# A change to a kernel

A Trainium2 kernel in Tile for eight cores. Each change is traced through the code before it is run; then its result is given, and at the end why.

## The inputs

From the reference program:

~~~python
kernel_name = 'mk_seq_preln_d1_jaxref_r8_f32816'
~~~

The reference program's inputs, by name, type and shape, before any split over the cores:

~~~text
L0_attn_x: bfloat16 [2, 1024, 128]
L0_attn_norm_w: bfloat16 [128]
L0_attn_Wq: bfloat16 [128, 128]
L0_attn_Wk: bfloat16 [128, 128]
L0_attn_Wv: bfloat16 [128, 128]
L0_attn_Wqf: bfloat16 [8, 16]
L0_attn_Wkf: bfloat16 [8, 16]
L0_attn_Wout: bfloat16 [256, 128]
L0_ffn_Wgate: bfloat16 [128, 8]
L0_ffn_bgate: bfloat16 [8]
L0_ffn_W1: bfloat16 [8, 128, 256]
L0_ffn_b1: bfloat16 [8, 256]
L0_ffn_W2: bfloat16 [8, 128, 256]
L0_ffn_b2: bfloat16 [8, 256]
L0_ffn_Wg: bfloat16 [8, 256, 256]
L0_ffn_bg: bfloat16 [8, 256]
L0_ffn_Wl: bfloat16 [8, 256, 256]
L0_ffn_bl: bfloat16 [8, 256]
L0_ffn_W3: bfloat16 [8, 256, 128]
L0_ffn_b3: bfloat16 [8, 128]
~~~

## The kernel

This version passes the check below.

~~~python
import numpy as np
import ml_dtypes
import concourse.bass as bass
import concourse.tile as tile
from concourse import mybir
BF = mybir.dt.bfloat16
F32 = mybir.dt.float32
ALU = mybir.AluOpType
ACT = mybir.ActivationFunctionType
AX = mybir.AxisListType
PSUM = bass.MemoryType.PSUM
GROUP = [list(range(8))]
NEG = -1.0e30
PR = mybir.dt.float32r
QK = mybir.dt.float32r
def input_shard_spec() -> dict[str, tuple]:
    return {}
def _consts():
    p = np.arange(128)
    ident = np.eye(128, dtype=np.float32)
    q = p % 64
    kk = p
    ok = (kk[None, :] >= q[:, None]) & (kk[None, :] <= q[:, None] + 64)
    ok_first = ok & ~((p[:, None] < 64) & (kk[None, :] < 64))
    ms = np.where(ok, 0.0, NEG).astype(np.float32)
    ms_first = np.where(ok_first, 0.0, NEG).astype(np.float32)
    bm16 = (p[:, None] // 8 == np.arange(16)[None, :]).astype(np.float32)
    m4 = ((p[:, None] % 32) // 8 == np.arange(4)[None, :]).astype(np.float32)
    common = np.concatenate([ident, ms, ms.T, bm16, m4], axis=1)
    per = []
    for r in range(8):
        first = r % 4 == 0
        w = np.array([1.0 if (s // 4 == r // 4 and s < r) else 0.0 for s in range(8)], np.float32)
        a = ms_first if first else ms
        per.append(np.concatenate([a, a.T, np.broadcast_to(w, (128, 8))], axis=1))
    bf = ml_dtypes.bfloat16
    tri = (p[:, None] <= p[None, :]).astype(np.float32) - 256.0 * ident
    iota = np.broadcast_to(np.arange(-255, 1, dtype=np.float32), (128, 256))
    moe = np.concatenate([tri, iota], axis=1)
    return common.astype(bf), np.stack(per).astype(bf), moe.astype(bf)
def kernel(tc: tile.TileContext, ins: dict, outs: list) -> None:
    nc = tc.nc
    full = lambda t: t[tuple([slice(None)] * len(t.shape))]
    out = full(outs[0]).rearrange("b t d -> (b t) d")
    I = {k.replace("L0_attn_", "").replace("L0_ffn_", ""): full(v) for k, v in ins.items()}
    x = I["x"].rearrange("b t d -> (b t) d")
    common_np, per_np, moe_np = _consts()
    cdram = nc.inline_tensor(common_np, name="cconst")
    mdram = nc.inline_tensor(moe_np, name="mconst")
    pdram = nc.inline_tensor(per_np, name="pconst")
    with (
        tc.sbuf_pool(name="wt", bufs=1) as wp,
        tc.sbuf_pool(name="work", bufs=1) as sp,
        tc.sbuf_pool(name="loop", bufs=3) as lp,
    ):
        warm = wp.tile([128, 512], BF, name="warm")
        nc.vector.memset(warm[:], 0.0)
        pid = nc.sync.partition_id()
        xs = wp.tile([128, 3, 128], BF, name="xs")
        nc.sync.dma_start(out=xs[:, 0:2, :], in_=x[bass.ds(pid * 256, 256), :].rearrange("(c p) d -> p c d", p=128))
        halo = (pid * 4 + 31) % 32
        nc.sync.dma_start(out=xs[0:64, 2, :], in_=x[bass.ds(halo * 64, 64), :])
        wfT = wp.tile([16, 20], BF, name="wfT")
        nc.scalar.dma_start(out=wfT[:, 0:8], in_=I["Wqf"].rearrange("a b -> b a"))
        nc.scalar.dma_start(out=wfT[:, 8:16], in_=I["Wkf"].rearrange("a b -> b a"))
        cst = wp.tile([128, 404], BF, name="cst")
        nc.scalar.dma_start(out=cst[:], in_=cdram[:, :])
        wqkv = wp.tile([128, 3, 128], BF, name="wqkv")
        nc.scalar.dma_start(out=wqkv[:, 0, :], in_=I["Wq"])
        nc.gpsimd.dma_start(out=wqkv[:, 1, :], in_=I["Wk"])
        nc.gpsimd.dma_start(out=wqkv[:, 2, :], in_=I["Wv"])
        nw_b = wp.tile([128, 1], BF, name="nw_b")
        nc.sync.dma_start(out=nw_b[:], in_=I["norm_w"].rearrange("(p o) -> p o", o=1))
        pst = wp.tile([128, 264], BF, name="pst")
        nc.sync.dma_start(out=pst[:], in_=pdram[bass.ds(pid, 1), :, :].rearrange("o p f -> p (o f)"))
        nc.scalar.preload_act_table_set("natural_log_exp_and_others")
        vaug = sp.tile([128, 4, 16, 9], BF, name="vaug")
        nc.gpsimd.memset(vaug[:, :, :, 8:9], 1.0)
        eps5 = wp.tile([128, 1], F32, name="eps5")
        nc.gpsimd.memset(eps5[:], 1e-5)
        ones = wp.tile([128, 128], BF, name="ones")
        nc.gpsimd.memset(ones[:], 1.0)
        eighth = wp.tile([128, 256], BF, name="eighth")
        nc.gpsimd.memset(eighth[:], 0.125)
        cmp_ = sp.tile([128, 2, 64], PR, name="cmp")
        nc.gpsimd.memset(cmp_[:, 1, :].bitcast(F32), 0.0)
        wout = wp.tile([128, 2, 128], BF, name="wout")
        brow = wp.tile([128, 128], BF, name="brow")
        nc.gpsimd.memset(brow[:], 0.0)
        mcst = wp.tile([128, 384], BF, name="mcst")
        b3 = wp.tile([8, 128], BF, name="b3")
        wgate_b = wp.tile([128, 8], BF, name="wgate_b")
        bgate_b = wp.tile([128, 8], BF, name="bgate_b")
        w1 = wp.tile([128, 8, 256], BF, name="w1")
        w2 = wp.tile([128, 8, 256], BF, name="w2")
        wg = wp.tile([128, 8, 2, 256], BF, name="wg")
        wl = wp.tile([128, 8, 2, 256], BF, name="wl")
        w3 = wp.tile([128, 8, 2, 128], BF, name="w3")
        def load_experts(a, b):
            e = slice(a, b)
            return [
                nc.sync.dma_start(out=w2[:, e], in_=I["W2"][e].rearrange("e h f -> h e f")),
                nc.sync.dma_start(out=w1[:, e], in_=I["W1"][e].rearrange("e h f -> h e f")),
                nc.sync.dma_start(out=wg[:, e], in_=I["Wg"][e].rearrange("e (k p) f -> p e k f", p=128)),
                nc.sync.dma_start(out=wl[:, e], in_=I["Wl"][e].rearrange("e (k p) f -> p e k f", p=128)),
                nc.sync.dma_start(out=w3[:, e], in_=I["W3"][e].rearrange("e (k p) f -> p e k f", p=128)),
            ]
        load_experts(0, 2)
        load_experts(2, 4)
        nc.sync.dma_start(out=wout[:], in_=I["Wout"].rearrange("(k p) d -> p k d", p=128))
        nc.sync.dma_start(out=wgate_b[:], in_=I["Wgate"])
        nc.sync.dma_start(out=bgate_b[:], in_=I["bgate"].rearrange("(o e) -> o e", o=1).broadcast_to([128, 8]))
        for n, nm in enumerate(["b2", "bg", "b1", "bl"]):
            nc.sync.dma_start(out=brow[16 * n : 16 * n + 16, :], in_=I[nm].rearrange("e (t f) -> (e t) f", f=128))
        nc.sync.dma_start(out=mcst[:], in_=mdram[:, :])
        nc.sync.dma_start(out=b3[:], in_=I["b3"])
        wpre = sp.tile([128, 8], F32, name="wpre")
        ident = cst[:, 0:128]
        ms1, mt1 = cst[:, 128:256], cst[:, 256:384]
        bm16, m4b = cst[:, 384:400], cst[:, 400:404]
        ms0, mt0, wpre_b = pst[:, 0:128], pst[:, 128:256], pst[:, 256:264]
        msk = [(ms0, mt0), (ms1, mt1)]
        kT = sp.tile([128, 320], BF, name="kT")
        qT = sp.tile([128, 256], BF, name="qT")
        gT = sp.tile([128, 256], BF, name="gT")
        kTm = sp.tile([128, 4, 320], BF, name="kTm")
        gTm = sp.tile([128, 2, 4, 128], BF, name="gTm")
        qTm = sp.tile([128, 4, 256], QK, name="qTm")
        kTf = sp.tile([128, 320], QK, name="kTf")
        qf = sp.tile([128, 5, 256], BF, name="qf")
        base = sp.tile([128, 2, 128], F32, name="base")
        allst = sp.tile([128, 8, 64], PR, name="allst")
        m4 = wp.tile([128, 4], F32, name="m4")
        identf = wp.tile([128, 128], F32, name="identf")
        kf = sp.tile([128, 2, 6, 16, 8], BF, name="kf")
        tmp_s = sp.tile([128, 2, 7, 4, 9], F32, name="tmp_s")
        ktok = sp.tile([128, 2, 16, 12], BF, name="ktok")
        negm = sp.tile([128, 2, 16], BF, name="negm")
        sched = mybir.DependencyInfo(mybir.DependencyClass.NoSync, mybir.DependencyReason.SCHED_ONLY)
        order = {}
        def follow(engine, inst):
            if engine in order:
                tc.add_manual_dep(inst.ins, order[engine].ins.name, sched, reason="program order")
            order[engine] = inst
            return inst
        def mm(*a, **k):
            return follow("pe", nc.tensor.matmul(*a, **k))
        def tp(*a, **k):
            return follow("pe", nc.tensor.transpose(*a, **k))
        def heat(dst, n):
            for _ in range(n):
                mm(dst, warm[:, 0:128], warm[:], start=True, stop=True, skip_group_check=True)
        def spin(dst, n, cols=512):
            for _ in range(n):
                nc.tensor.matmul(dst, warm[:, 0:128], warm[:, 0:cols], start=True, stop=True, skip_group_check=True)
        with tc.tile_pool(name="pp", bufs=1, space=PSUM) as pp:
            for i in range(8):
                if i != 5:
                    pp.tile([128, 512], F32, name=f"pb{i}", tag=f"b{i}")
                else:
                    pw_ = pp.tile([128, 512], F32, name=f"pb{i}", tag=f"b{i}")
            def bank(i, shape, dt=F32):
                return pp.tile(shape, dt, name=f"pb{i}", tag=f"b{i}")
            spin(pw_[:], 9)
            nc.vector.tensor_copy(m4[:], m4b)
            wf_rep = sp.tile([16, 16, 8], BF, name="wf_rep")
            nc.vector.tensor_copy(wf_rep[:], wfT[:, 0:8].unsqueeze(1).broadcast_to([16, 16, 8]))
            nc.vector.tensor_copy(wfT[:, 16:20], wfT[:, 8:12])
            kf_rep = sp.tile([16, 16, 12], BF, name="kf_rep")
            nc.vector.tensor_copy(kf_rep[:], wfT[:, 8:20].unsqueeze(1).broadcast_to([16, 16, 12]))
            nc.gpsimd.tensor_copy(identf[:], ident)
            nw = wp.tile([128, 1], F32, name="nw")
            nc.vector.tensor_copy(nw[:], nw_b[:])
            p = bank(0, [128, 128], BF)
            nc.tensor.transpose(p[:], wqkv[:, 0, :], ident)
            wqT = sp.tile([128, 128], PR, name="wqT")
            nc.scalar.copy(wqT[:], p[:])
            p = bank(1, [128, 192])
            nc.tensor.matmul(p[:], wf_rep[:].rearrange("p a b -> p (a b)"), kf_rep[:].rearrange("p a b -> p (a b)"), start=True, stop=True)
            bd = sp.tile([128, 16, 12], PR, name="bd")
            nc.vector.tensor_tensor(bd[:], p[:].rearrange("p (a b) -> p a b", a=16), bm16.unsqueeze(2).broadcast_to([128, 16, 12]), ALU.mult)
            p = bank(2, [128, 192])
            nc.tensor.matmul(p[:], wqT[:], bd[:].rearrange("p a b -> p (a b)"), start=True, stop=True)
            spin(pw_[:], 4)
            wn = sp.tile([128, 2, 128], PR, name="wn")
            nc.scalar.copy(wn[:], wqkv[:, 0:2, :])
            w12 = sp.tile([128, 320], PR, name="w12")
            nc.gpsimd.tensor_copy(w12[:, 0:192].rearrange("p (a b) -> p a b", a=16)[:, :, 0:8], wqkv[:, 1, :].rearrange("p (a b) -> p a b", a=16))
            nc.gpsimd.tensor_copy(w12[:, 0:192].rearrange("p (a b) -> p a b", a=16)[:, :, 8:12], wqkv[:, 1, :].rearrange("p (a b) -> p a b", a=16)[:, :, 0:4])
            nc.gpsimd.tensor_copy(w12[:, 192:320], wqkv[:, 2, :])
            w6 = sp.tile([128, 5, 16, 8], PR, name="w6")
            pw = p[:].rearrange("p (a b) -> p a b", a=16)
            nc.scalar.copy(w6[:, 0], pw[:, :, 0:8])
            for d in range(1, 5):
                nc.scalar.mul(w6[:, d], pw[:, :, d : d + 8], 0.25 if d == 4 else 0.5)
            st6 = sp.tile([128, 3, 6], F32, name="st6")
            mv = sp.tile([128, 3, 2], F32, name="mv")
            nc.vector.memset(mv[64:128, 2, :], 1.0)
            for c, n in ((0, 128), (1, 128), (2, 64)):
                nc.vector.bn_stats(st6[0:n, c, :], xs[0:n, c, :])
                nc.vector.bn_aggr(mv[0:n, c, :], st6[0:n, c, :])
            rh = sp.tile([128, 3], F32, name="rh")
            nc.vector.tensor_scalar(rh[:], mv[:, :, 1], 1.0 + 1e-6, 1e-11, ALU.mult, ALU.add)
            nc.scalar.activation(rh[:], rh[:], ACT.Ln)
            nc.scalar.activation(rh[:], rh[:], ACT.Exp, scale=-0.5)
            h = sp.tile([128, 3, 128], F32, name="h")
            for c, n in ((0, 128), (1, 128), (2, 64)):
                nc.vector.tensor_scalar(h[0:n, c, :], xs[0:n, c, :], mv[0:n, c, 0:1], rh[0:n, c : c + 1], ALU.subtract, ALU.mult)
            hT = sp.tile([128, 320], PR, name="hT")
            p = bank(4, [128, 320])
            nc.tensor.transpose(p[:, 64:192], h[:, 0, :], identf[:])
            nc.tensor.transpose(p[:, 192:320], h[:, 1, :], identf[:])
            nc.tensor.transpose(p[:, 0:64], h[0:64, 2, :], identf[0:64, 0:64])
            spin(pw_[:], 3)
            nc.vector.tensor_scalar(hT[:], p[:], nw[:], None, ALU.mult)
            ra = sp.tile([128, 2], F32, name="ra")
            nc.scalar.activation(ra[:], mv[:, 0:2, 1], ACT.Ln, bias=eps5[:])
            nc.scalar.activation(ra[:], ra[:], ACT.Exp, scale=-0.5)
            pk = [bank(c, [128, 320]) for c in range(2)]
            for c in range(2):
                nc.tensor.matmul(pk[c][:], hT[:, 64 + 128 * c : 192 + 128 * c], w12[:], start=True, stop=True)
            for c in range(2):
                nc.scalar.copy(ktok[:, c].rearrange("p a b -> p (a b)"), pk[c][:, 0:192])
                nc.scalar.copy(vaug[:, 2 * c + 1, :, 0:8], pk[c][:, 192:320].rearrange("p (a b) -> p a b", a=16))
            pkT = bank(2, [128, 320])
            nc.tensor.matmul(pkT[:], wn[:, 1, :], hT[:], start=True, stop=True)
            pq = bank(4, [128, 256])
            nc.tensor.matmul(pq[:], wn[:, 0, :], hT[:, 64:320], start=True, stop=True)
            pg0 = bank(3, [128, 256])
            nc.tensor.matmul(pg0[:], w6[:, 0].rearrange("p a b -> p (a b)"), hT[:, 64:320], start=True, stop=True)
            nc.vector.tensor_copy(kT[:], pkT[:])
            nc.scalar.copy(qT[:], pq[:])
            nc.scalar.copy(gT[:], pg0[:])
            spin(pw_[:], 4)
            pv = bank(5, [128, 2, 128])
            for c in range(2):
                nc.tensor.matmul(pv[:, c, :], hT[:, 128 * c : 128 * c + 128], w12[:, 192:320], start=True, stop=True)
            m4x = m4[:].unsqueeze(1).unsqueeze(3).broadcast_to([128, 7, 4, 9])
            for c in range(2):
                k0 = ktok[:, c, :, 0:8]
                wrap = bass.AP(k0.tensor, k0.offset, [k0.ap[0], [1, 5], [12, 16], [1, 8]])
                nc.vector.tensor_tensor(kf[:, c, 0:5], k0.unsqueeze(1).broadcast_to([128, 5, 16, 8]), wrap, ALU.mult)
                nc.gpsimd.tensor_copy(kf[:, c, 5], k0)
                pst_ = bank(6 + c, [128, 7, 36])
                for t in (6, 0, 1, 2, 3, 4, 5):
                    for g in range(4):
                        lhs = kf[:, c, t, 4 * g : 4 * g + 4, :].rearrange("p a b -> p (a b)") if t < 6 else ones[:, 32 * g : 32 * g + 32]
                        nc.tensor.matmul(
                            pst_[32 * g : 32 * g + 32, t, :],
                            lhs,
                            vaug[:, 2 * c + 1, 4 * g : 4 * g + 4, :].rearrange("p a b -> p (a b)"),
                            start=True, stop=True, tile_position=(0, 32 * g), skip_group_check=True,
                        )
                if c == 0:
                    for s in range(4):
                        nc.vector.tensor_scalar(kTm[:, s, :], kT[:], m4[:, s : s + 1], None, ALU.mult)
                    t = [bank(2 + g, [128, 4, 128]) for g in range(2)]
                    for gg in range(2):
                        nc.tensor.matmul(t[gg][:], ident, ms0.unsqueeze(1).broadcast_to([128, 4, 128]), start=True, stop=False, skip_group_check=True)
                    for ii in range(2):
                        for gg in range(2):
                            r = 32 * gg
                            s00 = nc.tensor.matmul(t[gg][64 * ii : 64 * ii + 64], qT[r : r + 32, 64 * ii : 64 * ii + 64], kTm[r : r + 32, :, 64 * ii : 64 * ii + 128], start=False, stop=True, tile_position=(r, 64 * ii), skip_group_check=True)
                    for gg in range(2):
                        red = nc.vector.tensor_reduce(negm[:, 0, 4 * gg : 4 * gg + 4], t[gg][:], AX.X, ALU.max, negate=True)
                        if gg:
                            follow("dve", red)
                nc.vector.tensor_tensor(tmp_s[:, c], pst_[:].rearrange("p t (s v) -> p t s v", s=4), m4x, ALU.mult)
            with nc.allow_low_precision(reason="rounded to the matmul operand format"):
                tot = nc.vector.tensor_reduce(cmp_[:, 1, 0:63].rearrange("p (t v) -> p t v", t=7), tmp_s[:].rearrange("p c t s v -> p t v c s"), AX.XY, ALU.add)
            with tc.collective(replica_groups=GROUP, shared_outs=[allst[:]], sems=1) as cc:
                (recv,) = cc.sems
                inc = cc.remote_dma_broadcast_einops(allst[:], cmp_[:, 1, :], remote_sem=recv, repeat="R p f -> S p R f")
                cc.wait_inc(recv, inc, acquire=[allst[:]])
            for c in range(2):
                nc.gpsimd.tensor_tensor(gTm[:, c], gT[:, 128 * c : 128 * c + 128].unsqueeze(1).broadcast_to([128, 4, 128]), m4b.unsqueeze(2).broadcast_to([128, 4, 128]), ALU.mult)
            nc.scalar.copy(kTf[:], pkT[:])
            nc.scalar.copy(vaug[:, 0::2, :, 0:8], pv[:].rearrange("p c (a b) -> p c a b", a=16))
            for s in range(4):
                nc.scalar.mul(qTm[:, s, :], pq[:], m4[:, s : s + 1])
            nc.scalar.activation(qf[:, 0, :], gT[:], ACT.Square, scale=0.5)
            nc.gpsimd.tensor_copy(wpre[:], wpre_b)
            for c in range(2):
                nc.gpsimd.tensor_scalar(base[:, c, :], xs[:, c, :], mv[:, c, 0:1], ra[:, c : c + 1], ALU.subtract, ALU.mult)
            nc.gpsimd.tensor_tensor(base[:], base[:], xs[:, 0:2, :], ALU.add)
        PT = sp.tile([128, 2, 16, 128], BF, name="PT")
        AT = sp.tile([128, 2, 16, 128], BF, name="AT")
        cat = sp.tile([128, 2, 2, 16, 8], BF, name="cat")
        x1 = sp.tile([128, 2, 128], F32, name="x1")
        x1T = sp.tile([128, 256], F32, name="x1T")
        yb = sp.tile([128, 2, 128], BF, name="yb")
        pos = sp.tile([128, 2, 8], F32, name="pos")
        cnt = sp.tile([128, 1], mybir.dt.int32, name="cnt")
        tri, iota1, iota2 = mcst[:, 0:128], mcst[:, 128:256], mcst[:, 256:384]
        pre = sp.tile([128, 63], F32, name="pre")
        pp_ = sp.tile([128, 63], F32, name="prefix")
        wst = sp.tile([128, 8, 63], F32, name="wst")
        mv2 = sp.tile([128, 2, 2], F32, name="mv2")
        st62 = sp.tile([128, 2, 6], F32, name="st62")
        r2 = sp.tile([128, 2], F32, name="r2")
        zz = sp.tile([128, 2, 2, 16], F32, name="zz")
        sx = sp.tile([128, 2, 7, 16, 9], BF, name="sx")
        bmx = bm16.unsqueeze(1).unsqueeze(3).broadcast_to([128, 7, 16, 9])
        wgate = wp.tile([128, 8], F32, name="wgate")
        wgc = wp.tile([128, 8], F32, name="wgc")
        bias = wp.tile([128, 4, 8, 2], F32, name="bias")
        gl = sp.tile([128, 2, 8], F32, name="gl")
        srt = sp.tile([128, 2, 8], F32, name="srt")
        nmid = sp.tile([128, 2], F32, name="nmid")
        sel = sp.tile([128, 2, 8], BF, name="sel")
        comb = sp.tile([128, 2, 8], F32, name="comb")
        combb = sp.tile([128, 2, 8], BF, name="combb")
        combT = sp.tile([8, 256], BF, name="combT")
        with (
            tc.tile_pool(name="pbig", bufs=3, space=PSUM, reuse_waits="tile") as pb,
            tc.tile_pool(name="psm", bufs=2, space=PSUM, reuse_waits="tile") as ps,
        ):
            def scores(c, hf):
                t = pb.tile([128, 2, 512], F32, name="p_s", tag="big")
                for gg in range(2):
                    mm(t[:, gg, :].rearrange("p (s k) -> p s k", s=4), ident, msk[c][0].unsqueeze(1).broadcast_to([128, 4, 128]), start=True, stop=False, skip_group_check=True)
                for ii in range(2):
                    i = 2 * c + ii
                    for gg in range(2):
                        r = 32 * (2 * hf + gg)
                        mm(
                            t[64 * ii : 64 * ii + 64, gg, :].rearrange("p (s k) -> p s k", s=4),
                            qT[r : r + 32, 64 * i : 64 * i + 64],
                            kTm[r : r + 32, :, 64 * i : 64 * i + 128],
                            start=False, stop=True, tile_position=(r, 64 * ii), skip_group_check=True,
                        )
                follow("dve", nc.vector.tensor_reduce(negm[:, c, 8 * hf : 8 * hf + 8], t[:].rearrange("p g (s k) -> p (g s) k", s=4), AX.X, ALU.max, negate=True))
            def linear(c, hf):
                t = pb.tile([128, 2, 512], F32, name="p_l", tag="big")
                for gg in range(2):
                    r = 32 * (2 * hf + gg)
                    mm(
                        t[:, gg, :].rearrange("p (s k) -> p s k", s=4),
                        kT[r : r + 32, 64 + 128 * c : 192 + 128 * c],
                        gTm[r : r + 32, c],
                        start=True, stop=True, tile_position=(r, 0), skip_group_check=True,
                    )
                a = AT[:, c, 8 * hf : 8 * hf + 8, :]
                nc.scalar.activation(a, t[:].rearrange("p g (s k) -> p (g s) k", s=4), ACT.Square, bias=1.0, scale=0.5)
                follow("pool", nc.gpsimd.affine_select(out=a, in_=a, pattern=[[0, 8], [1, 128]], compare_op=ALU.is_ge, fill=0.0, base=0, channel_multiplier=-1))
            def window(c, hf, fused=False):
                t = pb.tile([128, 2, 512], F32, name="p_t", tag="big")
                if fused:
                    nm = lp.tile([128, 8, 128], BF, name="nm")
                    follow("dve", nc.vector.tensor_tensor(nm[:], msk[c][0].unsqueeze(1).broadcast_to([128, 8, 128]), negm[:, c, 8 * hf : 8 * hf + 8].unsqueeze(2).broadcast_to([128, 8, 128]), ALU.add))
                else:
                    for gg in range(2):
                        mm(t[:, gg, :].rearrange("p (s k) -> p s k", s=4), ident, msk[c][1].unsqueeze(1).broadcast_to([128, 4, 128]), start=True, stop=False, skip_group_check=True)
                for ii in range(2):
                    i = 2 * c + ii
                    for gg in range(2):
                        r = 32 * (2 * hf + gg)
                        mm(
                            t[:, gg, :].rearrange("p (s k) -> p s k", s=4)[:, :, 64 * ii : 64 * ii + 64],
                            kTf[r : r + 32, 64 * i : 64 * i + 128],
                            qTm[r : r + 32, :, 64 * i : 64 * i + 64],
                            start=fused and ii == 0, stop=False, tile_position=(r, 0), skip_group_check=True,
                        )
                for gg in range(2):
                    for s in range(4):
                        hd = 8 * hf + 4 * gg + s
                        lhs = nm[:, 4 * gg + s, :] if fused else negm[:, c, hd : hd + 1].broadcast_to([128, 128])
                        mm(t[:, gg, 128 * s : 128 * s + 128], lhs, ident, start=False, stop=True, skip_group_check=True)
                return nc.scalar.activation(PT[:, c, 8 * hf : 8 * hf + 8, :], t[:].rearrange("p g (s k) -> p (g s) k", s=4), ACT.Exp, scale=float(1.0 / np.sqrt(8.0)))
            def lin_values(c):
                t = ps.tile([128, 2, 16, 9], F32, name="p_v", tag="sm")
                for hd in range(16):
                    mm(t[:, 0, hd, :], AT[:, c, hd, :], vaug[:, 2 * c + 1, hd, :], start=hd == 0, stop=False, skip_group_check=True)
                for k in range(7):
                    lhs = qf[:, k, 128 * c : 128 * c + 128] if k < 5 else (gT if k == 5 else eighth)[:, 128 * c : 128 * c + 128]
                    mm(t[:, 0].rearrange("p a b -> p (a b)"), lhs, sx[:, c, k].rearrange("p a b -> p (a b)"), start=False, stop=k == 6, skip_group_check=True)
                return t
            def win_values(t, c, hf, own):
                for hd in range(8 * hf, 8 * hf + 8):
                    for ii in range(2):
                        mm(t[64 * ii : 64 * ii + 64, hd, :], PT[:, c, hd, 64 * ii : 64 * ii + 64], vaug[:, 2 * c + ii, hd, :], start=own and hd == 0, stop=True, tile_position=(0, 64 * ii), skip_group_check=True)
            def dv(inst):
                return follow("dve", inst)
            def den_add(t, c):
                dv(nc.vector.tensor_scalar(zz[:, c, 0], t[:, :, 8], 1e-6, None, ALU.add))
            def den_inv(t, c, half):
                dv(nc.vector.reciprocal(zz[:, c, half], zz[:, c, 0] if half == 0 else t[:, :, 8]))
            def divide(t, c, half):
                dv(nc.vector.tensor_tensor(cat[:, c, half], t[:, :, 0:8], zz[:, c, half].unsqueeze(2).broadcast_to([128, 16, 8]), ALU.mult))
            def weigh_states():
                follow("pool", nc.gpsimd.tensor_tensor(wst[:], allst[:, :, 0:63].bitcast(F32), wpre[:].unsqueeze(2).broadcast_to([128, 8, 63]), ALU.mult))
            def prefix():
                pt = nc.vector.tensor_reduce(pp_[:], wst[:].rearrange("p r f -> p f r"), AX.X, ALU.add)
                follow("dve", pt)
                return pt
            def spread_prefix(pt):
                follow("dve", nc.vector.tensor_tensor(sx[:, 0], pp_[:, 0:63].rearrange("p (t v) -> p t v", t=7).unsqueeze(2).broadcast_to([128, 7, 16, 9]), bmx, ALU.mult))
                follow("dve", nc.vector.tensor_tensor(pre[:], pp_[:, 0:63], cmp_[:, 0, 0:63], ALU.add))
                sx1 = nc.vector.tensor_tensor(sx[:, 1], pre[:].rearrange("p (t v) -> p t v", t=7).unsqueeze(2).broadcast_to([128, 7, 16, 9]), bmx, ALU.mult)
                follow("dve", sx1)
                for d in load_experts(4, 6) + load_experts(6, 8):
                    tc.add_manual_dep(d.ins, pt.ins.name, mybir.DependencyInfo(mybir.DependencyClass.Sync, mybir.DependencyReason.DATA), reason="after the state exchange")
            def own_state():
                with nc.allow_low_precision(reason="rounded to the matmul operand format"):
                    follow("dve", nc.vector.tensor_reduce(cmp_[:, 0, 0:63].rearrange("p (t v) -> p t v", t=7), tmp_s[:, 0].rearrange("p t s v -> p t v s"), AX.X, ALU.add))
            def query_features(a):
                if True:
                    pr = ps.tile([128, 2, 256], F32, name="p_r", tag="sm")
                    for b in range(2):
                        mm(pr[:, b, :], w6[:, 1 + 2 * a + b].rearrange("p a b -> p (a b)"), hT[:, 64:320], start=True, stop=True)
                    follow("dve", nc.vector.tensor_tensor(qf[:, 1 + 2 * a : 3 + 2 * a, :], pr[:], gT[:].unsqueeze(1).broadcast_to([128, 2, 256]), ALU.mult))
            nc.gpsimd.tensor_copy(wgate[:], wgate_b[:])
            linear(0, 0)
            scores(0, 1)
            own_state()
            window(0, 0)
            query_features(0)
            linear(0, 1)
            scores(1, 0)
            query_features(1)
            weigh_states()
            window(0, 1)
            pt = prefix()
            scores(1, 1)
            linear(1, 0)
            spread_prefix(pt)
            window(1, 0)
            linear(1, 1)
            p = ps.tile([128, 8], F32, name="p_wm", tag="sm")
            mm(p[:], ones[:], wgate_b[:], start=True, stop=True)
            follow("dve", nc.vector.scalar_tensor_tensor(wgc[:], p[:], -1.0 / 128, wgate[:], ALU.mult, ALU.add))
            t0 = lin_values(0)
            win_values(t0[:, 1], 0, 0, False)
            win_values(t0[:, 1], 0, 1, False)
            den_add(t0[:, 0], 0)
            den_inv(t0[:, 0], 0, 0)
            den_inv(t0[:, 1], 0, 1)
            divide(t0[:, 0], 0, 0)
            divide(t0[:, 1], 0, 1)
            window(1, 1)
            def concat(c):
                pc = pb.tile([128, 2, 128], BF, name="p_cT", tag="big")
                for k in range(2):
                    tp(pc[:, k, :], cat[:, c, k].rearrange("p a b -> p (a b)"), ident)
                catT = lp.tile([128, 2, 128], BF, name="catT")
                dv(nc.vector.tensor_copy(catT[:], pc[:]))
                return catT
            def project(c, catT, pool, tag):
                po = pool.tile([128, 128], F32, name="p_o", tag=tag)
                for k in range(2):
                    mm(po[:], catT[:, k, :], wout[:, k, :], start=k == 0, stop=k == 1)
                dv(nc.vector.tensor_tensor(x1[:, c, :], po[:], base[:, c, :], ALU.add))
            def stats(c):
                dv(nc.vector.bn_stats(st62[:, c, :], x1[:, c, :]))
            def scale(c):
                dv(nc.vector.bn_aggr(mv2[:, c, :], st62[:, c, :]))
                nc.scalar.activation(r2[:, c : c + 1], mv2[:, c, 1:2], ACT.Ln, bias=eps5[:])
                return nc.scalar.activation(r2[:, c : c + 1], r2[:, c : c + 1], ACT.Exp, scale=-0.5)
            catT0 = concat(0)
            t1 = lin_values(1)
            project(0, catT0, pb, "big")
            tw = pb.tile([128, 16, 9], F32, name="p_w", tag="big")
            win_values(tw[:], 1, 0, True)
            win_values(tw[:], 1, 1, True)
            den_add(t1[:, 0], 1)
            stats(0)
            den_inv(t1[:, 0], 1, 0)
            scale(0)
            divide(t1[:, 0], 1, 0)
            den_inv(tw[:], 1, 1)
            divide(tw[:], 1, 1)
            px = pb.tile([128, 128], F32, name="p_xT", tag="big")
            tp(px[:], x1[:, 0, :], identf[:])
            dv(nc.vector.tensor_copy(x1T[:, 0:128], px[:]))
            catT1 = concat(1)
        fin = sp.tile([128, 256], BF, name="fin")
        P = sp.tile([128, 2, 8, 128], BF, name="P")
        PTb = sp.tile([128, 8, 2, 128], BF, name="PTb")
        xeb = sp.tile([128, 8, 128], BF, name="xeb")
        cs = sp.tile([128, 8], F32, name="cs")
        b3h = wp.tile([8, 128], BF, name="b3h")
        nc.gpsimd.tensor_scalar(b3h[:], b3[:], 0.5, None, ALU.mult)
        with (
            tc.tile_pool(name="pms", bufs=3, space=PSUM, reuse_waits="tile") as pms,
            tc.tile_pool(name="py", bufs=1, space=PSUM, reuse_waits="tile") as py,
            tc.tile_pool(name="pu2", bufs=1, space=PSUM, reuse_waits="tile") as pu2,
            tc.tile_pool(name="pu1", bufs=1, space=PSUM, reuse_waits="tile") as pu1,
            tc.tile_pool(name="pgt", bufs=1, space=PSUM, reuse_waits="tile") as pgt,
            tc.tile_pool(name="pln", bufs=1, space=PSUM, reuse_waits="tile") as pln,
        ):
            chained = [True]
            def em(*a, **k):
                i = nc.tensor.matmul(*a, **k)
                return follow("pe", i) if chained[0] else i
            def et(*a, **k):
                i = nc.tensor.transpose(*a, **k)
                return follow("pe", i) if chained[0] else i
            pacc = py.tile([128, 2, 128], F32, name="p_acc", tag="y")
            hot = pgt.tile([128, 512], F32, name="p_hot", tag="g")
            def residual(c):
                for t in range(2):
                    mm(pacc[64 * c : 64 * c + 64, t, :], identf[:].rearrange("p (h t) -> p t h", t=2)[:, t, :], x1[:, c, :], start=t == 0, stop=False, tile_position=(0, 64 * c), skip_group_check=True)
            def warmer(n):
                for _ in range(n):
                    mm(hot[:, 0:128], warm[:, 0:128], warm[:, 0:128], start=True, stop=True, skip_group_check=True)
            def flip(c):
                p = pms.tile([128, 128], F32, name="p_xT", tag="m")
                tp(p[:], x1[:, c, :], identf[:])
                dv(nc.vector.tensor_copy(x1T[:, 128 * c : 128 * c + 128], p[:]))
            def logits(c):
                p = pms.tile([128, 8], F32, name="p_gate", tag="m")
                mm(p[:], x1T[:, 128 * c : 128 * c + 128], wgc[:], start=True, stop=True)
                return p
            def gate_logits(c, p):
                dv(nc.vector.scalar_tensor_tensor(gl[:, c, :], p[:], r2[:, c : c + 1], bgate_b[:], ALU.mult, ALU.add))
            def gate_sort(c):
                dv(nc.vector.max(srt[:, c, :], gl[:, c, :]))
            def choose(c):
                dv(nc.vector.tensor_scalar(sel[:, c, :], gl[:, c, :], srt[:, c, 1:2], None, ALU.is_ge))
            def normed(c):
                nc.gpsimd.tensor_scalar(yb[:, c, :], x1[:, c, :], mv2[:, c, 0:1], r2[:, c : c + 1], ALU.subtract, ALU.mult)
            def weigh(c):
                nc.gpsimd.tensor_scalar(nmid[:, c : c + 1], srt[:, c, 0:1], srt[:, c, 1:2], -0.5, ALU.add, ALU.mult)
                th = nc.scalar.activation(comb[:, c, :], gl[:, c, :], ACT.Tanh, bias=nmid[:, c : c + 1], scale=1.0)
                tc.add_manual_dep(th.ins, tbl.ins.name, sched, reason="after the table load")
                dv(nc.vector.scalar_tensor_tensor(combb[:, c, :], comb[:, c, :], 1.0, sel[:, c, :], ALU.add, ALU.mult))
            def count(c):
                p = pms.tile([128, 8], F32, name="p_pos", tag="m")
                if c == 1:
                    mm(p[:], ones[:], sel[:, 0, :], start=True, stop=False)
                mm(p[:], tri, sel[:, c, :], start=c == 0, stop=True)
                return p
            def place_list(c, p):
                dv(nc.vector.tensor_copy(pos[:, c, :], p[:]))
            def bias_rows():
                p = pms.tile([8, 2, 128], BF, name="p_cbT", tag="m")
                for c in range(2):
                    et(p[:, c, :], combb[:, c, :], ident)
                nc.vector.tensor_copy(combT[:].rearrange("p (t m) -> p t m", t=2), p[:].rearrange("p c (h t) -> p t (c h)", t=2))
            def bias_rows_mm():
                for c in range(2):
                    em(pacc[:, c, :], combT[:, 128 * c : 128 * c + 128], b3h[:], start=False, stop=False, skip_group_check=True)
            def place(c, iota, es=range(8)):
                for e in es:
                    i = nc.vector.tensor_scalar(P[:, c, e, :], iota, pos[:, c, e : e + 1], None, ALU.is_equal)
                    if chained[0]:
                        dv(i)
            def dispatch(p, h, c):
                for j in range(2):
                    em(p[:, 2 * j : 2 * j + 2, :], yb[:, c, :], P[:, c, 4 * h + 2 * j : 4 * h + 2 * j + 2, :], start=c == 0 and j == 0, stop=c == 1, skip_group_check=True)
                if c == 1:
                    for j in range(2):
                        nc.scalar.copy(xeb[:, 4 * h + 2 * j : 4 * h + 2 * j + 2, :], p[:, 2 * j : 2 * j + 2, :])
            def slot_weights():
                p = pms.tile([128, 8], F32, name="p_cs", tag="m")
                for e in range(8):
                    for c in range(2):
                        em(p[:, e : e + 1], P[:, c, e, :], combb[:, c, e : e + 1], start=e == 0 and c == 0, stop=c == 1, skip_group_check=True)
                nc.vector.tensor_scalar(cs[:], p[:], 0.5, None, ALU.mult)
            def bias_in(p, n, j):
                em(p[:].rearrange("p i t q -> p (i t) q"), brow[:], ident[:, 16 * n + 4 * j : 16 * n + 4 * j + 4].unsqueeze(2).broadcast_to([128, 4, 128]), start=True, stop=False, skip_group_check=True)
            def up(j):
                u2 = pu2.tile([128, 2, 2, 128], F32, name="p_u2", tag="u2")
                u1 = pu1.tile([128, 2, 2, 128], F32, name="p_u1", tag="u1")
                for i in range(2):
                    for t in range(2):
                        em(u2[:, i, t, :], w2[:, 2 * j + i, 128 * t : 128 * t + 128], xeb[:, 2 * j + i, :], start=True, stop=True, skip_group_check=True)
                bias_in(u1, 2, j)
                for i in range(2):
                    for t in range(2):
                        em(u1[:, i, t, :], w1[:, 2 * j + i, 128 * t : 128 * t + 128], xeb[:, 2 * j + i, :], start=False, stop=True, skip_group_check=True)
                t2 = lp.tile([128, 2, 2, 128], BF, name="t2")
                z = lp.tile([128, 2, 2, 128], BF, name="z")
                for i in range(2):
                    for t in range(2):
                        if j < 2 and i:
                            nc.vector.tensor_scalar(t2[:, i, t, :], u2[:, i, t, :], bias[:, 0, 2 * j + i, t : t + 1], None, ALU.add)
                        else:
                            nc.scalar.activation(t2[:, i, t, :], u2[:, i, t, :], ACT.Identity, bias=bias[:, 0, 2 * j + i, t : t + 1])
                for i in range(2):
                    nc.vector.tensor_tensor(z[:, i], u1[:, i], t2[:, i], ALU.mult)
                return z
            def gates(j, z):
                g = pgt.tile([128, 2, 2, 128], F32, name="p_g", tag="g")
                for i in range(2):
                    for t in range(2):
                        for k in range(2):
                            em(g[:, i, t, :], wg[:, 2 * j + i, k, 128 * t : 128 * t + 128], z[:, i, k, :], start=k == 0, stop=k == 1, skip_group_check=True)
                s = lp.tile([128, 2, 2, 128], BF, name="s")
                for i in range(2):
                    for t in range(2):
                        nc.scalar.activation(s[:, i, t, :], g[:, i, t, :], ACT.Silu, bias=bias[:, 1, 2 * j + i, t : t + 1])
                return s
            def lins(j, z, s):
                l = pln.tile([128, 2, 2, 128], F32, name="p_l", tag="l")
                last = j == 3
                if last:
                    bias_in(l, 3, j)
                for i in range(2):
                    for t in range(2):
                        for k in range(2):
                            em(l[:, i, t, :], wl[:, 2 * j + i, k, 128 * t : 128 * t + 128], z[:, i, k, :], start=k == 0 and not last, stop=k == 1, skip_group_check=True)
                o = lp.tile([128, 2, 2, 128], BF, name="o")
                for i in range(2):
                    if last:
                        nc.vector.tensor_tensor(o[:, i], l[:, i], s[:, i], ALU.mult)
                        continue
                    for t in range(2):
                        nc.vector.scalar_tensor_tensor(o[:, i, t, :], l[:, i, t, :], bias[:, 3, 2 * j + i, t : t + 1], s[:, i, t, :], ALU.add, ALU.mult)
                return o
            def back(c):
                p = (pln, pms)[c].tile([128, 8, 128], BF, name="p_PT", tag="lm"[c])
                for e in range(8):
                    et(p[:, e, :], P[:, c, e, :], ident)
                return p
            def back_copy(c, p):
                for h in range(2):
                    (nc.scalar.copy if c and h else nc.vector.tensor_copy)(PTb[:, 4 * h : 4 * h + 4, :, 64 * c : 64 * c + 64], p[:, 4 * h : 4 * h + 4, :].rearrange("p e (h t) -> p e t h", t=2))
            def down(j, o):
                p = pms.tile([128, 2, 128], F32, name="p_ye", tag="m")
                yw = lp.tile([128, 2, 128], BF, name="yw")
                for i in range(2):
                    for k in range(2):
                        em(p[:, i, :], o[:, i, k, :], w3[:, 2 * j + i, k, :], start=k == 0, stop=k == 1, skip_group_check=True)
                nc.vector.tensor_tensor(yw[:], p[:], cs[:, 2 * j : 2 * j + 2].unsqueeze(2).broadcast_to([128, 2, 128]), ALU.mult)
                return yw
            def down_last(j, o):
                yw = lp.tile([128, 2, 128], BF, name="yw")
                ps_ = [pms.tile([128, 128], F32, name="p_ye", tag="m") for _ in range(2)]
                for i in range(2):
                    for k in range(2):
                        em(ps_[i][:], o[:, i, k, :], w3[:, 2 * j + i, k, :], start=k == 0, stop=k == 1, skip_group_check=True)
                    nc.scalar.mul(yw[:, i], ps_[i][:], cs[:, 2 * j + i : 2 * j + i + 1])
                return yw
            def collect(j, yw, last):
                for i in range(2):
                    for t in range(2):
                        em(pacc[:, t, :], PTb[:, 2 * j + i, t, :], yw[:, i, :], start=False, stop=last and i == 1, skip_group_check=True)
            def experts(first):
                iota = iota1 if first else iota2
                if not first:
                    place(0, iota)
                    back_copy(0, back(0))
                    place(1, iota)
                pd = [pms.tile([128, 4, 128], F32, name="p_xe", tag="m") for _ in range(2)]
                for h in range(2):
                    dispatch(pd[h], h, 0)
                for h in range(2):
                    dispatch(pd[h], h, 1)
                if first:
                    bias_rows()
                z = up(0)
                slot_weights()
                if first:
                    heat(hot[:], 2)
                yw = o = None
                for j in range(4):
                    zn = up(j + 1) if j < 3 else None
                    if j > 1:
                        collect(j - 2, yw, False)
                    s = gates(j, z)
                    if j == 0:
                        back_copy(1, back(1))
                    if j > 0:
                        yw = down(j - 1, o)
                    o = lins(j, z, s)
                    if j == 0 and first:
                        bias_rows_mm()
                    z = zn
                collect(2, yw, False)
                yw = down_last(3, o)
                collect(3, yw, True)
            project(1, catT1, pms, "m")
            pg0 = logits(0)
            gate_logits(0, pg0)
            stats(1)
            gate_sort(0)
            last_exp = scale(1)
            tbl = nc.scalar.preload_act_table_set("silu_and_others")
            tc.add_manual_dep(tbl.ins, last_exp.ins.name, sched, reason="table after exp")
            flip(1)
            choose(0)
            normed(0)
            residual(0)
            pp0 = count(0)
            place_list(0, pp0)
            place(0, iota1, range(0, 2))
            pg1 = logits(1)
            gate_logits(1, pg1)
            place(0, iota1, range(2, 3))
            gate_sort(1)
            place(0, iota1, range(3, 4))
            choose(1)
            warmer(6)
            normed(1)
            place(0, iota1, range(4, 7))
            pp1 = count(1)
            place_list(1, pp1)
            place(0, iota1, range(7, 8))
            place(1, iota1)
            p = pms.tile([128, 128], BF, name="p_bias", tag="m")
            tp(p[:], brow[:], ident)
            nc.scalar.copy(bias[:].rearrange("p a b c -> p (a b c)"), p[:, 0:64])
            warmer(3)
            pt0 = back(0)
            residual(1)
            weigh(0)
            weigh(1)
            p = pms.tile([128, 8], F32, name="p_cnt", tag="m")
            for c in range(2):
                em(p[:], ones[:], sel[:, c, :], start=c == 0, stop=c == 1)
            nc.vector.tensor_reduce(cnt[:], p[:], AX.X, ALU.max)
            back_copy(0, pt0)
            experts(True)
            chained[0] = False
            most = nc.values_load(cnt[0:1, 0:1], min_val=0, max_val=256)
            with tc.If(most > 128):
                experts(False)
            nc.vector.tensor_copy(fin[:], pacc[:].rearrange("p a b -> p (a b)"))
        every = sp.tile([128, 8, 256], BF, name="every")
        rows = out.rearrange("(r p c) d -> p r (c d)", p=128, c=2)
        halves = [slice(0, 64), slice(64, 128)]
        with tc.collective(replica_groups=GROUP, shared_outs=[every[:]], sems=2) as cc:
            incs = [cc.remote_dma_broadcast_einops(every[h], fin[h], remote_sem=cc.sems[n], repeat="R p f -> S p R f") for n, h in enumerate(halves)]
            for n, h in enumerate(halves):
                cc.wait_inc(cc.sems[n], incs[n], acquire=[every[h]])
        for n, h in enumerate(halves):
            (nc.sync, nc.scalar)[n].dma_start(out=rows[h], in_=every[h])
~~~

## The check

Each version is built for the chip and then run in the instruction-level simulator with its race detector on. The run must end, and the outputs must be finite and agree with the reference within bounds. A version can fail by a data race, a semaphore race, a deadlock, NaN or inf, wrong values, a read of memory that it has not written, or a refusal by the build. The simulator fills memory that was never written with NaN and refuses most reads of bytes that still belong to an earlier tile. Tile gives a tile its slot at its first write; tiles of one tag take their slots in the order in which the code first writes them, while other ready work may be reordered; a deadlock over slots is found when the kernel is built.

## Change 1, to the kernel above

~~~diff
--- before.py
+++ after.py
@@ -477,6 +477,7 @@
         P = sp.tile([128, 2, 8, 128], BF, name="P")
         PTb = sp.tile([128, 8, 2, 128], BF, name="PTb")
         xeb = sp.tile([128, 8, 128], BF, name="xeb")
+        x1h = sp.tile([128, 2, 2, 128], BF, name="x1h")
         cs = sp.tile([128, 8], F32, name="cs")
         b3h = wp.tile([8, 128], BF, name="b3h")
         nc.gpsimd.tensor_scalar(b3h[:], b3[:], 0.5, None, ALU.mult)
@@ -497,9 +498,14 @@
                 return follow("pe", i) if chained[0] else i
             pacc = py.tile([128, 2, 128], F32, name="p_acc", tag="y")
             hot = pgt.tile([128, 512], F32, name="p_hot", tag="g")
-            def residual(c):
-                for t in range(2):
-                    mm(pacc[64 * c : 64 * c + 64, t, :], identf[:].rearrange("p (h t) -> p t h", t=2)[:, t, :], x1[:, c, :], start=t == 0, stop=False, tile_position=(0, 64 * c), skip_group_check=True)
+            def split(c):
+                nc.gpsimd.tensor_copy(x1h[:, c, 0], x1[:, c, :])
+                nc.gpsimd.tensor_tensor(x1h[:, c, 1], x1[:, c, :], x1h[:, c, 0], ALU.subtract)
+            def residual():
+                for part in range(2):
+                    for t in range(2):
+                        for c in range(2):
+                            em(pacc[64 * c : 64 * c + 64, t, :], ident.rearrange("p (h t) -> p t h", t=2)[:, t, :], x1h[:, c, part], start=part == 0 and t == 0, stop=False, tile_position=(0, 64 * c), skip_group_check=True)
             def warmer(n):
                 for _ in range(n):
                     mm(hot[:, 0:128], warm[:, 0:128], warm[:, 0:128], start=True, stop=True, skip_group_check=True)
@@ -540,10 +546,10 @@
             def bias_rows_mm():
                 for c in range(2):
                     em(pacc[:, c, :], combT[:, 128 * c : 128 * c + 128], b3h[:], start=False, stop=False, skip_group_check=True)
-            def place(c, iota, es=range(8)):
+            def place(c, iota, es=range(8), engine=nc.vector):
                 for e in es:
-                    i = nc.vector.tensor_scalar(P[:, c, e, :], iota, pos[:, c, e : e + 1], None, ALU.is_equal)
-                    if chained[0]:
+                    i = engine.tensor_scalar(P[:, c, e, :], iota, pos[:, c, e : e + 1], None, ALU.is_equal)
+                    if chained[0] and engine is nc.vector:
                         dv(i)
             def dispatch(p, h, c):
                 for j in range(2):
@@ -569,16 +575,10 @@
                 for i in range(2):
                     for t in range(2):
                         em(u1[:, i, t, :], w1[:, 2 * j + i, 128 * t : 128 * t + 128], xeb[:, 2 * j + i, :], start=False, stop=True, skip_group_check=True)
-                t2 = lp.tile([128, 2, 2, 128], BF, name="t2")
                 z = lp.tile([128, 2, 2, 128], BF, name="z")
                 for i in range(2):
                     for t in range(2):
-                        if j < 2 and i:
-                            nc.vector.tensor_scalar(t2[:, i, t, :], u2[:, i, t, :], bias[:, 0, 2 * j + i, t : t + 1], None, ALU.add)
-                        else:
-                            nc.scalar.activation(t2[:, i, t, :], u2[:, i, t, :], ACT.Identity, bias=bias[:, 0, 2 * j + i, t : t + 1])
-                for i in range(2):
-                    nc.vector.tensor_tensor(z[:, i], u1[:, i], t2[:, i], ALU.mult)
+                        nc.vector.scalar_tensor_tensor(z[:, i, t, :], u2[:, i, t, :], bias[:, 0, 2 * j + i, t : t + 1], u1[:, i, t, :], ALU.add, ALU.mult)
                 return z
             def gates(j, z):
                 g = pgt.tile([128, 2, 2, 128], F32, name="p_g", tag="g")
@@ -622,7 +622,8 @@
                 for i in range(2):
                     for k in range(2):
                         em(p[:, i, :], o[:, i, k, :], w3[:, 2 * j + i, k, :], start=k == 0, stop=k == 1, skip_group_check=True)
-                nc.vector.tensor_tensor(yw[:], p[:], cs[:, 2 * j : 2 * j + 2].unsqueeze(2).broadcast_to([128, 2, 128]), ALU.mult)
+                for i in range(2):
+                    nc.scalar.mul(yw[:, i], p[:, i, :], cs[:, 2 * j + i : 2 * j + i + 1])
                 return yw
             def down_last(j, o):
                 yw = lp.tile([128, 2, 128], BF, name="yw")
@@ -652,7 +653,7 @@
                 z = up(0)
                 slot_weights()
                 if first:
-                    heat(hot[:], 2)
+                    residual()
                 yw = o = None
                 for j in range(4):
                     zn = up(j + 1) if j < 3 else None
@@ -679,31 +680,31 @@
             tbl = nc.scalar.preload_act_table_set("silu_and_others")
             tc.add_manual_dep(tbl.ins, last_exp.ins.name, sched, reason="table after exp")
             flip(1)
+            warmer(4)
             choose(0)
             normed(0)
-            residual(0)
+            split(0)
+            pg1 = logits(1)
             pp0 = count(0)
+            gate_logits(1, pg1)
             place_list(0, pp0)
-            place(0, iota1, range(0, 2))
-            pg1 = logits(1)
-            gate_logits(1, pg1)
-            place(0, iota1, range(2, 3))
+            warmer(6)
             gate_sort(1)
-            place(0, iota1, range(3, 4))
+            place(0, iota1, range(0, 1))
             choose(1)
-            warmer(6)
             normed(1)
-            place(0, iota1, range(4, 7))
+            place(0, iota1, range(1, 4))
             pp1 = count(1)
             place_list(1, pp1)
-            place(0, iota1, range(7, 8))
+            place(0, iota1, range(6, 8), nc.gpsimd)
+            place(0, iota1, range(4, 6))
             place(1, iota1)
+            split(1)
             p = pms.tile([128, 128], BF, name="p_bias", tag="m")
             tp(p[:], brow[:], ident)
             nc.scalar.copy(bias[:].rearrange("p a b c -> p (a b c)"), p[:, 0:64])
             warmer(3)
             pt0 = back(0)
-            residual(1)
             weigh(0)
             weigh(1)
             p = pms.tile([128, 8], F32, name="p_cnt", tag="m")
~~~

### Trace

1. The hunks, in order.
 - New SBUF tile `x1h` [128, 2, 2, 128] BF in `sp`.
 - `residual(c)`, F32 through `identf`, becomes `split(c)` on GpSimd plus one `residual()` in bf16, both accumulating in `pacc` (pool `py`, one bank).
 - `place` gains an `engine` argument.
 - `up` drops `t2` and its additions; one VectorE instruction per (i, t) now forms `z` from `u2`, `bias` and `u1`.
 - `down` scales `p_ye` with two `nc.scalar.mul` calls instead of one VectorE multiply.
 - `experts(True)` runs `residual()` where `heat(hot[:], 2)` stood.
 - The routing part is reordered: `logits(1)` precedes `count(0)`, the `warmer` calls move, experts 6 and 7 of `place(0, ...)` go to GpSimd, and `split(1)` follows `place(1, iota1)`.

2. `x1h` takes 2·2·128·2 = 1024 B per partition. The removed `t2` was 2·2·128·2 = 1024 B in a pool with `bufs=3`, so 3072 B go. Space shrinks.

3. Are the bytes of `x1h` written before they are read? `split(c)` writes `x1h[:, c, 0]` by `tensor_copy` from `x1[:, c, :]`, then `x1h[:, c, 1]` by `tensor_tensor(..., ALU.subtract)`. `split(0)` and `split(1)` both stand before `experts(True)`. The subtract reads the high part on the same engine; the Trainium skill (GPSIMD Engine Reference) says that a wait is needed where another core wrote the partition. Here the partitions match, and Tile adds its dependencies in any case. All operands are SBUF, which GpSimd may reach.

4. Does splitting lose precision? The high part carries about 8 significant bits and the low part about 8 more of the remainder. The sum is accurate to roughly 2^-16 relative. The products with identity entries are exact and PSUM adds in fp32. That is no fault.

5. Do the `start` flags of `residual()` clear something live? The trips are part 0, t 0, c 0 (start, partitions 0-63), then c 1 (start, partitions 64-127), then t 1 for both c without start, then part 1 without start.
 The PSUM page says `first_mm` clears the bank over the quadrants written. The c 0 start clears quadrants 0 and 1, and the c 1 start clears quadrants 2 and 3; neither touches the other half.
 The t 1 writes find clear bits and overwrite; all four part 1 writes add. The last trip (part 1, t 1, c 1) adds onto set bits.

6. Is `pacc` written earlier than this start? `bias_rows_mm()` runs in the loop at `j == 0 and first`, after `residual()`, and both use `em`, chained through `follow("pe", ...)`. `collect` begins at j = 2. `experts(False)` does not call `residual()`, so the sum is not cleared. The move closes.

7. Operands of that matmul: `ident.rearrange("p (h t) -> p t h", t=2)[:, t, :]` is [128, 64] bf16 and `x1h[:, c, part]` is [128, 128] bf16. The output is 64 partitions at 64c with `tile_position=(0, 64 * c)`. Shapes and dtypes agree.

8. Does the new order of `pms` (three slots of tag "m") lock? First writes: `p_o` slot 0, `p_gate`(0) slot 1, `p_xT` slot 2, `p_gate`(1) slot 0, `p_pos`(0) slot 1, `p_pos`(1) slot 2, `p_bias` slot 0, `p_cnt` slot 1.
 Slot 0 is freed by the add into `x1[:, 1, :]`, slot 1 by `gate_logits(0)`, slot 2 by the flip copy. The second `p_gate` is freed by `gate_logits(1, pg1)`, which on the VectorE chain precedes `place_list(0, pp0)`, and `p_pos`(0) is freed by the latter.
 On the PE chain `logits(1)` waits only for the flip copy and `count(0)` only for `choose(0)`, both earlier on the VectorE chain. No cycle forms.

9. Are all eight slices of `P[:, 0]` written before `back(0)`? VectorE writes 0, then 1-3, then 4-5; GpSimd writes 6-7 from `iota1` and `pos[:, 0, e : e + 1]`, after `place_list(0, pp0)`. The union is 0..7. Operands and output are SBUF. GpSimd already runs `tensor_scalar` with pointer scalars in `normed`; whether `is_equal` is accepted there the Trainium skill does not say, so nothing rests on it.

10. `hot` is now written only by `warmer` and read by nobody; its slot goes to `p_g` after the last `warmer(3)`. With `heat` gone, no later writer remains. Closed.

11. In `down`, `nc.scalar.mul(yw[:, i], p[:, i, :], cs[...])` reads PSUM on ScalarE with a [128, 1] scale, the form `down_last` uses. `cs` is written by `slot_weights()` before the loop. `collect` waits on `yw`; the slot of `p_ye` is freed by the two reads.

12. The changed line in `up`: `nc.vector.scalar_tensor_tensor(z[:, i, t, :], u2[:, i, t, :], bias[:, 0, 2 * j + i, t : t + 1], u1[:, i, t, :], ALU.add, ALU.mult)`. Where do the two tensor inputs live? `u2 = pu2.tile(...)` and `u1 = pu1.tile(...)`, and both pools are opened with `space=PSUM`.
 Both tensor inputs are therefore PSUM; `bias` is an SBUF pointer scalar and does not count. The first trip, j 0, i 0, t 0, reads 128 fp32 columns of each bank; a middle trip (j 2, i 0, t 1) and the last (j 3, i 1, t 1) have the same form, 16 instructions per pass.

13. Is that legal? The Trainium skill's page "PSUM — Partial Sum Buffer" states that a VectorE instruction may take at most one tensor input from PSUM, and that trn2, given two, reads the second as zeros without an error. The named exceptions are the `MATCH_VALUE_LOAD` pairs, and this is not one.
 The old code met the rule: `t2` was written to SBUF and `tensor_tensor(z[:, i], u1[:, i], t2[:, i], ALU.mult)` had one PSUM input. The `lins` line has `l` in PSUM and `s` in SBUF.

14. What follows? If the instruction reached the chip, `u1` would read as 0 and every `z` would be (u2 + bias)·0 = 0, so the gates and linears would see only biases and the expert output would be wrong. As an operand combination outside the hardware rules, it is what a build check can refuse beforehand, on every schedule, since the memory spaces are static. Which of the two happens first is not settled by the printed lines; a refusal would come before any value exists.

15. Weighing: the residual move, slot order, GpSimd placement and space all close. The one fault is the two-PSUM operand line in `up`, certain on all trips. The likeliest first meeting is a refusal at the build; wrong finite values come second. A pass would need a build and simulator that both ignore the rule.

Verdict before the run: the build refuses it (chance of passing: 24 in 100).

### Result

The version was refused by the build.

~~~text
AssertionError: scalar_tensor_tensor: in0 and in1 cannot both be in PSUM; an instruction reads at most one non-scalar input from PSUM (copy one to SBUF first)
~~~

## Trying a fix

Steps 12 and 13 found it: the refused `scalar_tensor_tensor` is the new line in `up`, where `in0` is `u2` and `in1` is `u1`, both PSUM. One must be copied to SBUF first; copying `u1` keeps the fused add and multiply. No other printed line pairs two PSUM tensors.

~~~diff
--- before.py
+++ after.py
@@ -576,8 +576,11 @@
                     for t in range(2):
                         em(u1[:, i, t, :], w1[:, 2 * j + i, 128 * t : 128 * t + 128], xeb[:, 2 * j + i, :], start=False, stop=True, skip_group_check=True)
+                u1s = lp.tile([128, 2, 2, 128], BF, name="u1s")
                 z = lp.tile([128, 2, 2, 128], BF, name="z")
                 for i in range(2):
-                    for t in range(2):
-                        nc.vector.scalar_tensor_tensor(z[:, i, t, :], u2[:, i, t, :], bias[:, 0, 2 * j + i, t : t + 1], u1[:, i, t, :], ALU.add, ALU.mult)
+                    nc.scalar.copy(u1s[:, i], u1[:, i])
+                for i in range(2):
+                    for t in range(2):
+                        nc.vector.scalar_tensor_tensor(z[:, i, t, :], u2[:, i, t, :], bias[:, 0, 2 * j + i, t : t + 1], u1s[:, i, t, :], ALU.add, ALU.mult)
                 return z
             def gates(j, z):
~~~

Each fused instruction now has one PSUM tensor, `u2`, and one SBUF tensor, `u1s`, the operand pattern already used in `lins`. The new tile takes 3072 B per partition, exactly what `t2` took. It rounds `u1` to bf16 where the kernel used to round `u2` plus bias, so the error should stay similar. The remaining risk is a fault elsewhere in the change that the refusal hid, such as `is_equal` on GpSimd; that seems small. Chance of passing: 86 in 100.

The patched version passed the check.

The run confirms that the build accepts the copy through `u1s` and that the outputs stay within bounds; the patched version was not run on a chip. The patch cures the fault. It keeps the fused add and multiply and gives up only the saved SBUF step: `u1` now passes through ScalarE and is rounded to bf16. Putting `u2` into SBUF instead would also meet the rule.

## Why change 1 failed

The PSUM page of the Trainium skill decides the case: a VectorE instruction may take at most one tensor input from PSUM, and pointer scalars do not count. The memory spaces are fixed when the line is built, so no schedule avoids the refusal.

Before the change `t2` protected these lines: the sum of `u2` and the bias went to SBUF first, and the product read only `u1` from PSUM.

On a chip. The build refuses this version, so no program exists and nothing reaches a chip.

The trace in hindsight. The forecast was right, and by the real cause: steps 12 and 13 hold and decide the case.

Step 8 is false where it says "`logits(1)` waits only for the flip copy and `count(0)` only for `choose(0)`". `logits(1)` also needs slot 0, freed by the add into `x1[:, 1, :]`, and `count(0)` also needs slot 1, freed by `gate_logits(0, pg0)`; the step lists both releases itself. They come earlier on the VectorE chain, so no cycle follows.

Step 14 left open whether the build refuses; the message settles it. Step 9 left `is_equal` on GpSimd open. The patched version keeps it, as it keeps `split`, `residual()` and the ScalarE scaling in `down`, and passes.

To carry over. When a change fuses two operations into one VectorE instruction and removes the SBUF tile between them, look up the pool of each tensor input of the new instruction: at most one may be in PSUM, pointer scalars not counted.
